# A change to a kernel

A Trainium2 kernel in raw Bass for eight cores. Each change is traced through the code before it is run; then its result is given, and at the end why.

## The inputs

From the reference program:

~~~python
kernel_name = 'mk_seq_postln_d1_jaxref_1024_42c891'
def setup_inputs(seed: int = 0):
    np.random.seed(seed)
    _w = jnp.asarray
    def _L0_attn_setup():
        import jax, jax.numpy as jnp
        import numpy as np
        D_MODEL = 1024
        NUM_HEADS = 16
        HEAD_DIM = D_MODEL // NUM_HEADS
        B, L = (2, 2048)
        key = jax.random.key(seed)
        k1, k2, k3 = jax.random.split(key, 3)
        x = jax.random.normal(k1, (B, L, D_MODEL), dtype=jnp.float32)
        w_qkv = jax.random.normal(k2, (D_MODEL, 3 * D_MODEL), dtype=jnp.float32) / np.sqrt(D_MODEL)
        w_out = jax.random.normal(k3, (D_MODEL, D_MODEL), dtype=jnp.float32) / np.sqrt(D_MODEL)
        return {'x': x, 'w_qkv': w_qkv, 'w_out': w_out}
    _L0_attn_in = _L0_attn_setup()
    def _L0_ffn_setup():
        import jax, jax.numpy as jnp
        import numpy as np
        EPS = 1e-08
        def _ternary_linear(x, w):
            alpha = jnp.mean(jnp.abs(w))
            w_t = jnp.sign(w) * (jnp.abs(w) > 0.5 * alpha).astype(w.dtype)
            w_q = w + jax.lax.stop_gradient(w_t - w)
            d = x.shape[-1]
            rms = jnp.sqrt(jnp.sum(x * x, axis=-1, keepdims=True)) / jnp.sqrt(jnp.asarray(d, x.dtype))
            x_norm = x / (rms + EPS)
            return jnp.einsum('bsd,fd->bsf', x_norm, w_q)
        key = jax.random.key(seed)
        k1, k2, k3 = jax.random.split(key, 3)
        d_model, d_ff = (1024, 4096)
        B, S = (4, 4096)
        x = jax.random.normal(k1, (B, S, d_model), dtype=jnp.float32)
        w_up = jax.random.normal(k2, (d_ff, d_model), dtype=jnp.float32) * 0.02
        w_down = jax.random.normal(k3, (d_model, d_ff), dtype=jnp.float32) * 0.02
        return {'x': x, 'w_up': w_up, 'w_down': w_down}
    _L0_ffn_in = _L0_ffn_setup()
    _d = {
        "L0_attn_x": _L0_attn_in["x"],
        "L0_attn_w_qkv": _L0_attn_in["w_qkv"],
        "L0_attn_w_out": _L0_attn_in["w_out"],
        "L0_ffn_w_up": _L0_ffn_in["w_up"],
        "L0_ffn_w_down": _L0_ffn_in["w_down"],
    }
    _x0 = _d["L0_attn_x"]
    _d["L0_attn_x"] = jax.random.normal(jax.random.fold_in(jax.random.key(seed), 1), (8, 4096, 1024), dtype=_x0.dtype)
    del _x0
    return _d
~~~

## The kernel

This version passes the check below. Parts that the changes do not touch are left out, as marked.

~~~python
from collections import deque
from contextlib import ExitStack
import ml_dtypes
import numpy as np
import concourse.bass as bass
import concourse.mybir as mybir
from concourse.bass_utils import run_bass_kernel_spmd
F32 = mybir.dt.float32
BF16 = mybir.dt.bfloat16
FP8 = mybir.dt.float8e4
AF = mybir.ActivationFunctionType
ALU = mybir.AluOpType
AX = mybir.AxisListType
S = 4096
D = 1024
H = 16
FF = 4096
NP = 8
NCH = 8
NT = 32
NFB = 32
G1 = 4
# ... lines 23 to 25 left out
KV_SLOT = {0: 0, 1: 1, 2: 2, 3: 3, 5: 0, 6: 1, 7: 2, 4: 3}
W_ORDER = [0, 1, 2, 4, 3, 5, 6, 7]
PARKED = 4
SECOND = [5, 6, 7, 4]
NQS = 6
NPB = 5
BATCH = 2
LAG = 2
MM512, MM256, MM128 = 216.0, 112.0, 58.0
QKV_NS = 16 * MM512 + 32 * MM128
class Filler:
    def __init__(self):
        self.gens = deque()
        self.credit = 0.0
        self.done = 0.0
        self.total = 0.0
        self.later = []
    def add(self, *gens):
# ... lines 44 to 46 left out
    def defer(self, pieces, fn):
        self.later.append([pieces, fn])
# ... lines 49 to 88 left out
    rows = [(j, max(0, j - 4 * c), 0) for j in js]
    if len(js) == 2:
        rows[1] = (js[1], 3, -384)
    return rows
class Plan:
    def __init__(self):
        self.rows = []
        self.units = []
        self.fill = {}
        self.turns = [0, 0]
        self.idle = deque([0, 1])
        self.prior = {}
        self.build()
    def put(self, *row):
        self.rows.append(row)
    def take(self, *key):
        k = self.idle.popleft()
        self.turns[k] += 1
        self.fill[key] = (k, self.turns[k])
    def give(self, *key):
        self.idle.append(self.fill[key][0])
    def nth(self, *kinds):
        out = {}
        for row in self.rows:
            if row[0] in kinds:
                out[row[1:]] = len(out) + 1
        return out
    def att_units(self, pairs, c):
        units = [(j,) for j in range(4 * c + 1)]
        units += [(4 * c + 1, 4 * c + 3), (4 * c + 2,)]
        return [(p, c, js) for p in pairs for js in units]
    def build(self):
        put, take, give = self.put, self.take, self.give
# ... lines 122 to 129 stand in the diff
            for part in parts:
                put("load_w", W_ORDER[n], part)
        load_w(0, 1)
# ... lines 133 to 139 left out
        def gemm(part, p, c):
            take(part, p, c)
            for i in range(4):
                put("gemm", part, p, c, i)
                if i < 3:
                    yield 2 * MM512
        def qkv(p, c):
# ... lines 147 to 165 stand in the diff
                put("v_mm", p, c, t4)
                if t4 < 3:
                    yield 8 * MM128
# ... lines 169 to 171 left out
            if p == PARKED:
                put("park_v", c)
            give("v", p, c)
# ... lines 175 to 195 stand in the diff
            self.units.append((p, c, js))
            put("sc", u)
            pend.append(u)
        def emit_pv():
            u = pend.popleft()
            p, c, js = self.units[u]
            put("pv", u)
            pvs[0] += 1
            if js[-1] == 4 * c + 2 and c == NCH - 1:
# ... lines 205 to 210 stand in the diff
                emit_pv()
        def fetch(n):
# ... lines 213 to 262 left out
        def load_q(m):
            if m < len(entries):
                put("load_q", m, *entries[m], len(self.units) if m >= NQS else 0)
        full = sum(4 * c + 2.5 for c in range(NCH))
# ... lines 267 to 270 left out
        work.total = len(order) * QKV_NS
# ... lines 272 to 274 left out
        for p, c, units in first:
            while ("bias", p, c) not in seen:
                work.step()
# ... lines 278 to 284 stand in the diff
            elif p == G1 - 1 and c == NCH - 2:
                while ("bias", 7, 0) not in seen:
                    work.step()
# ... lines 288 to 311 left out
        put("unpark", 2)
        def att_trans(c):
# ... lines 314 to 321 stand in the diff
            return [tile(tt) for tt in range(4)]
        def proj(i):
# ... lines 324 to 337 left out
        def xn_trans(i):
# ... lines 339 to 355 left out
        def sums(s):
# ... lines 357 to 360 left out
        def down(i):
# ... lines 362 to 371 left out
            def normed():
                put("final", i)
# ... lines 374 to 418 stand in the diff
            work.finish()
            if 0 <= half < 16:
                up(half)
class Waits:
    def __init__(self, engine):
        self.engine = engine
        self.met = {}
    def wait_ge(self, sem, value):
        if value > self.met.get(sem.name, 0):
            self.met[sem.name] = value
            self.engine.wait_ge(sem, value)
def turn(sems, n):
    return sems[n % len(sems)], 16 * (n // len(sems) + 1)
def build_program():
# ... lines 433 to 437 left out
    wout_h = nc.dram_tensor("w_out", [D, D], F32, kind="ExternalInput")
    wup_h = nc.dram_tensor("w_up", [NFB, 128, 1024], F32, kind="ExternalInput")
# ... lines 440 to 446 stand in the diff
    wup8_h = nc.dram_tensor("wup8_s", [128, NFB * 1024], FP8)
    wdn8_h = nc.dram_tensor("wdn8_s", [128, NFB * 1024], FP8)
    bf = ml_dtypes.bfloat16
    idn_h = nc.inline_tensor(np.eye(128, dtype=bf), "idn")
    tri_h = nc.inline_tensor(np.triu(np.ones((128, 128), np.float32)).astype(bf),
                             "tri")
    blk_np = np.zeros((128, 128), np.float32)
# ... lines 454 to 461 stand in the diff
    ctx = ExitStack()
    def sb(stack, name, shape, dtype):
        return stack.enter_context(nc.sbuf_tensor(name, shape, dtype))
# ... lines 465 to 471 stand in the diff
        return bass.AP(pw, k, [[3, 128], [0, n]])
# ... lines 473 to 486 stand in the diff
    park.close()
    atto = sb(ctx, "atto", [128, 4, D], BF16)
    one = ExitStack()
    xT = sb(one, "xT", [128, NCH, 8, 512], BF16)
    qt = sb(one, "qt", [128, 2, S], BF16)
    wq = sb(one, "wq", [128, 2, 3, 8, 128], BF16)
    wr = sb(one, "wr", [128, 3, 1024], F32)
    wneg = sb(one, "wneg", [128, 1024], BF16)
# ... lines 495 to 501 stand in the diff
    two = ExitStack()
    wo = sb(two, "wo", [128, 8, D], BF16)
    wup8 = sb(two, "wup8", [128, 16, 8, 128], FP8)
    wdn8 = sb(two, "wdn8", [128, NFB, 1024], FP8)
    hT = sb(two, "hT", [128, NFB, 256], BF16)
# ... lines 507 to 515 stand in the diff
    def keys(p, c, j, h):
        if p == PARKED and c == 0:
# ... lines 518 to 525 left out
    pv = ctx.enter_context(nc.psum_tensor("pv", [128, 2, 512], F32))
    mm = [ctx.enter_context(nc.psum_tensor(f"mm{i}", [128, 512], F32))
          for i in range(2)]
    mmb = [m.bitcast(BF16) for m in mm]
    def sem(name):
        return ctx.enter_context(nc.semaphore(name))
    def sem_ring(name, n):
        return [sem(f"{name}{i}") for i in range(n)]
    filled = sem_ring("filled", 2)
    sc_done, pv_done = sem("sc_done"), sem("pv_done")
# ... lines 536 to 542 stand in the diff
    xn_done, x1_done, y_done = sem("xn_done"), sem("x1_done"), sem("y_done")
    hsq_done, acc_done = sem("hsq_done"), sem("acc_done")
    dve_link = sem("dve_link")
    sq_done, bias_done = sem("sq_done"), sem("bias_done")
    ln1_done, rms_done, ln2_done = sem("ln1_done"), sem("rms_done"), sem("ln2_done")
    pool_link = sem("pool_link")
    const_in = sem("const_in")
# ... lines 550 to 552 left out
    ast_out = sem_ring("ast_out", 2)
    wr_in = sem_ring("wr_in", 3)
    ter_out = sem_ring("ter_out", 2)
    qs_in = sem_ring("qs_in", NQS)
    kpk_out, vpk_out = sem_ring("kpk_out", 2), sem_ring("vpk_out", 2)
    k_in, v_in = sem_ring("k_in", 3), sem_ring("v_in", 3)
    att_in = sem("att_in")
# ... lines 560 to 564 left out
    plan = Plan()
    rows, units, fill, prior = plan.rows, plan.units, plan.fill, plan.prior
    PART = {"q": 0, "k": 1, "v": 2}
    n_w = {key: n - 1 for key, n in plan.nth("load_w").items()}
    n_qst = {key: n - 1 for key, n in plan.nth("q_out").items()
# ... lines 570 to 579 stand in the diff
            n_sq[row[0][0], row[1], row[2]] = len(n_sq) + 1
    pv_at = {units[row[1]]: n + 1 for n, row in
             enumerate(r for r in rows if r[0] == "pv")}
    mask_at, exp_at = {}, {}
    for row in rows:
# ... lines 585 to 590 left out
    with ctx, two, nc.Block("main") as block:
        @block.tensor
        def _(e):
            w = Waits(e)
            atts = 0
            for row in rows:
                kind = row[0]
                if kind == "gemm":
                    part, p, c, i = row[1:]
                    k, n = fill[part, p, c]
# ... lines 601 to 604 left out
                    for ch in (2 * i, 2 * i + 1):
                        w.wait_ge(*turn(x_in, 2 * c + ch // 4))
                        ins = e.matmul(mm[k][:], wt[:, PART[part], ch, :],
                                       xT[:, c, ch, :], start=(ch == 0),
                                       stop=(ch == 7))
                    if i == 3:
                        ins.then_inc(filled[k], 1)
                elif kind == "v_mm":
# ... lines 613 to 618 left out
                    for ch in range(8):
                        ins = e.matmul(mm[k][:, 128 * t4:128 * t4 + 128],
                                       xT[:, c, ch, 128 * t4:128 * t4 + 128],
                                       wt[:, 2, ch, :], start=(ch == 0),
                                       stop=(ch == 7))
# ... lines 624 to 647 stand in the diff
                             stop=True).then_inc(filled[k], 1)
                elif kind == "sc":
                    u = row[1]
                    p, c, js = units[u]
# ... lines 652 to 659 left out
                    if p == PARKED:
                        w.wait_ge(*unparked(k_in, c, js[-1]))
# ... lines 662 to 665 left out
                    for j, r, shift in blocks(c, js):
                        for h in range(2):
                            ins = e.matmul(
# ... lines 669 to 673 left out
                elif kind == "pv":
                    u = row[1]
                    p, c, js = units[u]
# ... lines 677 to 685 left out
                    if js[0] == 0:
                        w.wait_ge(att_done, atts)
                    tail = [4 * c, 4 * c + 1, 4 * c + 2, 4 * c + 2]
                    for j, r, shift in blocks(c, js):
                        for h in range(2):
                            for s in range(r, 4):
                                ins = e.matmul(
# ... lines 693 to 698 left out
                    ins.then_inc(pv_done, 1)
                elif kind == "att_out":
                    atts += 1
                elif kind == "trans":
                    c, tt = row[1:]
# ... lines 704 to 711 stand in the diff
                                          idn[:])
                    ins.then_inc(filled[k], 1)
                elif kind == "proj":
# ... lines 715 to 722 left out
                    for ch in range(4 * half, 4 * half + 4):
                        ins = e.matmul(
# ... lines 725 to 728 left out
                    if half == 1:
                        ins.then_inc(filled[k], 1)
                elif kind == "xn_trans":
# ... lines 732 to 735 left out
                    for ch in range(8):
                        ins = e.transpose(mmb[k][:, 128 * ch:128 * ch + 128],
                                          xn[:, i % 2, 128 * ch:128 * ch + 128],
                                          idn[:])
                    ins.then_inc(filled[k], 1)
                elif kind == "up":
                    s, g = row[1:]
# ... lines 743 to 750 stand in the diff
                            ins = e.matmul(mm[k][:, 256 * b:256 * b + 256],
                                           wup8[:, (2 * g + b) % 16, ch, :],
                                           xnT[:, ch, :], start=(ch == 0),
                                           stop=(ch == 7))
                    ins.then_inc(filled[k], 1)
                elif kind == "sums":
# ... lines 757 to 760 left out
                    for t in range(2):
                        ins = e.matmul(mm[k][:, t:t + 1],
                                       acc[:, 128 * t:128 * t + 128],
                                       onef[:, 0:1], start=True, stop=True)
                    ins.then_inc(filled[k], 1)
                elif kind == "down":
# ... lines 767 to 770 left out
                    for fb in range(4 * f, 4 * f + 4):
# ... lines 772 to 774 left out
                        ins = e.matmul(
# ... lines 776 to 782 left out
        def _(e):
# ... lines 784 to 790 left out
            for row in rows:
# ... lines 792 to 806 left out
                elif kind == "q_out":
# ... lines 808 to 810 left out
                    if p < G1:
                        if prior["qt", p, c] is not None:
                            w.wait_ge(pv_done, prior["qt", p, c])
                        dst = qt[:, p % 2, 512 * c:512 * c + 512]
                    else:
                        i = n_qst[p, c]
                        if i >= 2:
                            w.wait_ge(*turn(q_out, i - 2))
                            old = [x for x in n_qst if n_qst[x] == i - 2][0]
                            w.wait_ge(sq_done, n_sq["q", old[0], old[1]])
                        dst = qst[:, i % 2]
                    e.tensor_copy(dst, mm[k][:]).then_inc(emptied[k], 1)
                elif kind == "v_out":
                    p, c = row[1:]
                    k, n = fill["v", p, c]
                    w.wait_ge(filled[k], n)
                    w.wait_ge(ones_set, 2)
                    if p == PARKED:
                        if c >= 2:
                            w.wait_ge(*turn(vpk_out, c - 2))
                        dst = bass.AP(vpk, c % 2 * 520,
                                      [[2 * 520, 128], [130, 4], [65, 2],
                                       [1, 64]])
                    else:
                        if prior["slot", p, c] is not None:
                            w.wait_ge(pv_done, prior["slot", p, c])
                        dst = bass.AP(vs, (KV_SLOT[p] * NT + 4 * c) * 130,
                                      [[4 * NT * 130, 128], [130, 4], [65, 2],
                                       [1, 64]])
                    e.tensor_copy(
                        dst,
# ... lines 842 to 878 stand in the diff
                    if u in mask_at:
                        n = len(js)
# ... lines 881 to 887 stand in the diff
                                                   [1, 128]]),
                            ALU.mult).then_inc(masked, 1)
                elif kind == "att_out":
                    p, c = row[1:]
                    i = (p * NCH + c) % 2
                    w.wait_ge(pv_done, pv_at[p, c, (4 * c + 2,)])
                    links += 1
                    e.reciprocal(
                        rec[:, i].rearrange("p (h s) -> p h s", h=2),
# ... lines 897 to 920 stand in the diff
                                        [1, 64]]),
                        bass.AP(rec, 8 * i, [[16, 128], [4, 2], [1, 4],
                                             [0, 64]]),
                        ALU.mult).then_inc(att_done, 1)
# ... lines 925 to 931 left out
                elif kind == "thr":
                    k, n = fill["thr",]
                    w.wait_ge(abs_done, 128)
                    e.reduce_sum(thr[:, 0:2],
                                 aas[:].rearrange("p (w n) -> p w n", w=2),
                                 axis=AX.X).then_inc(thr_done, 1)
                    w.wait_ge(filled[k], n)
# ... lines 939 to 982 left out
                elif kind == "proj_out":
# ... lines 984 to 986 left out
                    w.wait_ge(filled[k], n)
# ... lines 988 to 992 left out
                    e.bn_stats(st[:, i % 4, 6 * h:6 * h + 6], yh
                               ).then_inc(dve_link, 1)
                elif kind == "ln1":
                    i = row[1]
                    w.wait_ge(dve_link, links)
                    e.bn_aggr(st[:, i % 4, 12:14], st[:, i % 4, 0:12]
                              ).then_inc(ag1_done, 1)
                elif kind == "normed":
                    i = row[1]
                    s = st[:, i % 4]
                    w.wait_ge(ln1_done, i + 1)
# ... lines 1004 to 1017 stand in the diff
                    w.wait_ge(xn_done, i + 1)
                    e.tensor_scalar(yb[:, i % 4], yb[:, i % 4], s[:, 12:13],
                                    s[:, 18:19], ALU.subtract, ALU.mult
                                    ).then_inc(x1_done, 1)
                elif kind == "xn_trans":
                    i = row[1]
                    k, n = fill["xn_trans", i]
                    w.wait_ge(filled[k], n)
                    if i >= 2:
                        ku, nu = fill["up", i // 2 - 1, 15]
                        w.wait_ge(filled[ku], nu)
# ... lines 1029 to 1117 left out
        def _(e):
            w = Waits(e)
            links = 0
            for row in rows:
                kind = row[0]
                if kind == "load_w":
                    p, part = row[1:]
                    n = W_ORDER.index(p)
                    if n >= 2:
                        k, t = fill["v", W_ORDER[n - 2], NCH - 1]
                        w.wait_ge(filled[k], t)
# ... lines 1129 to 1139 left out
                elif kind in ("k_out", "q_out"):
                    p, c = row[1:]
                    which = kind[0]
# ... lines 1143 to 1149 stand in the diff
                    elif which == "k":
                        src = kt[:, KV_SLOT[p], 512 * c:512 * c + 512]
                    elif p < G1:
                        src = qt[:, p % 2, 512 * c:512 * c + 512]
                    else:
                        src = qst[:, n_qst[p, c] % 2]
                    e.tensor_tensor(sqb[:, 0 if which == "k" else 1], src, src,
# ... lines 1157 to 1172 stand in the diff
                    c = row[1]
                    k, n = fill["v", W_ORDER[-1], c]
                    w.wait_ge(filled[k], n)
# ... lines 1176 to 1180 left out
                elif kind == "ln1":
# ... lines 1182 to 1184 left out
                    e.tensor_scalar(s[:, 14:15], s[:, 13:14], EPS_LN, None,
                                    ALU.add).then_inc(pool_link, 1)
                    w.wait_ge(pool_link, links + 1)
                    e.tensor_tensor(s[:, 15:17], s[:, 13:15], power(0, 2),
                                    ALU.pow).then_inc(pool_link, 1)
                    w.wait_ge(pool_link, links + 2)
                    e.tensor_scalar(s[:, 17:18], s[:, 16:17], EPS_RMS, None,
                                    ALU.mult).then_inc(pool_link, 1)
# ... lines 1193 to 1199 left out
                elif kind == "sums":
# ... lines 1201 to 1204 left out
                    e.tensor_tensor(r[:, 2:4], r[:, 0:2], power(0, 2), ALU.pow
                                    ).then_inc(pool_link, 1)
                    w.wait_ge(pool_link, links + 1)
                    e.tensor_scalar(r[:, 4:6], r[:, 2:4], EPS_RMS, None,
                                    ALU.add).then_inc(pool_link, 1)
                    w.wait_ge(pool_link, links + 2)
# ... lines 1211 to 1213 left out
                elif kind == "ln2":
# ... lines 1215 to 1217 left out
                    e.tensor_scalar(z[:, 14:15], z[:, 13:14], EPS_LN, None,
                                    ALU.add).then_inc(pool_link, 1)
                    links += 1
                    w.wait_ge(pool_link, links)
                    e.tensor_tensor(z[:, 15:16], z[:, 14:15], power(1, 1),
                                    ALU.pow).then_inc(ln2_done, 1)
        @block.sync
# ... lines 1225 to 1231 stand in the diff
                if kind == "q_out":
                    p, c = row[1:]
                    if p >= G1:
# ... lines 1235 to 1237 left out
                        e.dma_start(q_h[p - G1, :, 512 * c:512 * c + 512],
                                    qst[:, i % 2]
# ... lines 1240 to 1253 stand in the diff
                        w.wait_ge(abs_done, 2 * (n - 3) + 2)
                    elif n >= 67:
# ... lines 1256 to 1267 left out
                elif kind == "park_k":
# ... lines 1269 to 1271 left out
                    e.dma_start(k_h[:, 512 * c:512 * c + 512], kpk[:, c % 2]
                                ).then_inc(turn(kpk_out, c)[0], 16)
# ... lines 1274 to 1280 left out
                elif kind == "unpark":
                    i = row[1]
                    a, b = ((0, 4), (0, 8), (8, 32))[i]
                    for c in ((0, 1, 6, 7) if i == 0 else ()):
                        w.wait_ge(*turn(kpk_out, c))
                        w.wait_ge(*turn(vpk_out, c))
                    if i == 0:
                        kd, vd = k0[:], v0[:]
                    else:
                        w.wait_ge(pv_done, att_end(G1 - 1))
# ... lines 1291 to 1296 left out
                elif kind == "load_q":
                    m, c, p, done = row[1:]
                    w.wait_ge(*turn(q_out, n_qst[p, c]))
                    if done > 0:
                        w.wait_ge(sc_done, done)
                    e.dma_start(qs[:, m % NQS],
                                q_h[p - G1, :, 512 * c:512 * c + 512]
# ... lines 1304 to 1311 stand in the diff
                    else:
                        for a in (6, 7):
                            w.wait_ge(*turn(kpk_out, a))
# ... lines 1315 to 1321 stand in the diff
                elif kind == "load_xr":
                    i = row[1]
# ... lines 1324 to 1331 left out
                elif kind == "load_dn":
                    q = row[1]
                    k, n = fill["v", W_ORDER[-1], q + 4]
                    w.wait_ge(filled[k], n)
# ... lines 1336 to 1392 left out
~~~

## The check

Each version is built for the chip and then run in the instruction-level simulator with its race detector on. The run must end, and the outputs must be finite and agree with the reference within bounds. A version can fail by a data race, a semaphore race, a deadlock, NaN or inf, wrong values, a read of memory that it has not written, or a refusal by the build. The simulator fills memory that was never written with NaN and refuses most reads of bytes that still belong to an earlier tile. The race detector takes semaphore waits and drains, with what follows from them, as order. Queue order serves between TensorE's matmuls and transposes, except in the row-tile case below; on another engine it does not order a compute instruction's write after an earlier compute instruction's read, whatever the distance. It also counts as data races, when nothing orders them, two engines on one PSUM bank and 32-partition quadrant, reads included; two matmuls from different row tiles of one tiling mode into one bank and quadrant; and two Pool instructions in which different Q7 cores both read or both write the same 16 partitions, the cores being counted from each operand's start partition. A wait on an engine's compute instruction covers its earlier compute instructions. Most reads of SBUF or PSUM bytes last written under another tensor's name are refused, padding included.

## Change 1, to the kernel above

~~~diff
--- before.py
+++ after.py
@@ -122,8 +122,7 @@
         work = Filler()
         pend = deque()
         seen = set()
-        norm_slot = {}
-        norm_of = {}
+        normed_last = [None]
         slot_end, pair_end = {}, {}
         pvs = [0]
         def load_w(n, *parts):
@@ -147,19 +146,18 @@
             n = W_ORDER.index(p)
             self.prior["slot", p, c] = slot_end.get(KV_SLOT[p])
             yield from gemm("k", p, c)
-            self.prior["sq", "k", p, c] = norm_of.get("k")
+            self.prior["sq", "k", p, c] = normed_last[0]
             put("k_out", p, c)
             if p == PARKED:
                 put("park_k", c)
             give("k", p, c)
-            work.defer(6, lambda: norm(p, c, "k"))
             yield 2 * MM512
             yield from gemm("q", p, c)
-            self.prior["sq", "q", p, c] = norm_of.get("q")
+            self.prior["sq", "q", p, c] = normed_last[0]
             self.prior["qt", p, c] = pair_end.get(p - 2)
             put("q_out", p, c)
             give("q", p, c)
-            work.defer(6, lambda: norm(p, c, "q"))
+            work.defer(7, lambda: norm(p, c))
             yield 2 * MM512
             take("v", p, c)
             for t4 in range(4):
@@ -175,21 +173,16 @@
             yield 8 * MM128
             if p == W_ORDER[-1]:
                 free_x(c)
-        def norm(p, c, w):
-            n = W_ORDER.index(p)
-            i = 2 * (c % 2) + n if n < 2 else (n * NCH + c) % 4
-            self.prior["norm", p, c] = (i, norm_slot.get(i))
-            take("norm", w, p, c)
-            put("norm", w, p, c)
-            give("norm", w, p, c)
-            norm_of[w] = ("norm", w, p, c)
-            if w == "q":
-                work.defer(4, lambda: bound(p, c, i))
-        def bound(p, c, i):
+        def norm(p, c):
+            take("norm", p, c)
+            put("norm", p, c)
+            give("norm", p, c)
+            normed_last[0] = (p, c)
+            work.defer(4, lambda: bound(p, c))
+        def bound(p, c):
             take("bound", p, c)
             put("bound", p, c)
             give("bound", p, c)
-            norm_slot[i] = (p, c)
             seen.add(("bias", p, c))
         def emit_sc(p, c, js):
             u = len(self.units)
@@ -205,6 +198,14 @@
                 slot_end[KV_SLOT[p]] = pair_end[p] = pvs[0]
             if js[-1] == 4 * c + 2:
                 put("att_out", p, c)
+                outs[c] += 1
+                load_att()
+        outs, next_att = [0] * NCH, [0, 0]
+        def load_att():
+            c = next_att[0]
+            if c < NCH and outs[c] == NP and next_att[1] == c:
+                put("load_att", c)
+                next_att[0] += 1
         def drain(lag, more):
             while pend and len(pend) > lag + more * (
                     self.units[pend[0]][2][0] == 0):
@@ -278,7 +279,6 @@
             if p == G1 - 1 and c == NCH - 1:
                 while ("q_out", 7, 1) not in self.rows:
                     work.step()
-                put("load_att", 0)
                 for m in range(4, NQS):
                     load_q(m)
                 units = self.att_units(SECOND, 0) + units
@@ -314,8 +314,9 @@
             def tile(tt):
                 take("trans", c, tt)
                 put("trans", c, tt)
-                if tt == 3 and c + 1 < NCH:
-                    put("load_att", c + 1)
+                if tt == 3:
+                    next_att[1] += 1
+                    load_att()
                 put("trans_out", c, tt)
                 give("trans", c, tt)
                 yield 8 * MM128
@@ -374,45 +375,47 @@
                 if i + 4 < NT:
                     put("load_xr", i + 4)
             work.defer(4, normed)
+        todo = deque(u for c in range(1, NCH)
+                     for u in self.att_units(SECOND, c))
+        filler = [0.0, 0.0] + [
+            32 * MM512 + 16 * MM128 + (s % 2 == 0) * 32 * MM128
+            + (s > 2) * (60 + 128 * MM512) for s in range(2, 16)]
+        share = len(todo) / sum(filler)
+        owed = 0.0
         for s in range(2, 19):
-            gens, late, total = [], [], 0.0
+            gens, late = [], []
             half = s - 2
             prev = s - 3
             trans = []
             if s % 2 == 0 and 0 <= half < 16:
                 trans = att_trans(half // 2)
-                total += 32 * MM128
             if 0 <= prev < 16:
                 gens.append(woven(down(2 * prev), 3, sums(prev), *trans))
-                total += 60 + 64 * MM512
             else:
                 gens += trans
             if 0 <= half < 16:
                 gens += [proj(2 * half), proj(2 * half + 1)]
-                total += 32 * MM512
                 trans = [xn_trans(2 * half), xn_trans(2 * half + 1)]
-                total += 16 * MM128
             else:
                 trans = []
             if 0 <= prev < 16:
                 gens.append(woven(down(2 * prev + 1), 5, *trans))
-                total += 64 * MM512
             else:
                 late = trans
             work.add(*gens)
             if s < 16:
-                c = s // 2
-                units = self.att_units(SECOND, c)
-                m = len(units) // 2
-                units = units[:m] if s % 2 == 0 else units[m:]
-                pace = total / len(units)
+                owed += share * filler[s]
+                count = 2 * round(owed / 2) if s < 15 else len(todo)
+                owed -= count
+                units = [todo.popleft() for _ in range(count)]
+                pace = filler[s] / len(units)
                 if s == 2:
                     pace *= 2.0
                 for n in range(0, len(units), 2):
-                    for unit in units[n:n + 2]:
-                        emit_sc(*unit)
-                        if unit[2] == (4 * c + 2,):
-                            load_q(4 * c + SECOND.index(unit[0]) + NQS)
+                    for p, c, js in units[n:n + 2]:
+                        emit_sc(p, c, js)
+                        if js == (4 * c + 2,):
+                            load_q(4 * c + SECOND.index(p) + NQS)
                     work.pull(pace * len(units[n:n + 2]))
                     drain(LAG, 1)
                 work.add(*late)
@@ -440,7 +443,7 @@
     wdn_h = nc.dram_tensor("w_down", [NFB, 128, 1024], F32,
                            kind="ExternalInput")
     out_h = nc.dram_tensor("out", [S, D], F32, kind="ExternalOutput")
-    att_h = nc.dram_tensor("att_s", [S, 128 * G1], BF16)
+    att_h = nc.dram_tensor("att_s", [S, D], BF16)
     q_h = nc.dram_tensor("q_s", [G2, 128, S], BF16)
     k_h = nc.dram_tensor("k_s", [128, S], BF16)
     v_h = nc.dram_tensor("v_s", [128, NT * 130], BF16)
@@ -454,8 +457,6 @@
     blk_np[0:64, 0:64] = 1.0
     blk_np[64:128, 64:128] = 1.0
     blk_h = nc.inline_tensor(blk_np.astype(bf), "blk")
-    o64_h = nc.inline_tensor(np.full((128, 128), 1.0 / 64.0, np.float32)
-                             .astype(bf), "o64")
     onef_h = nc.inline_tensor(np.ones((128, 128), np.float32), "onef")
     pw_h = nc.inline_tensor(np.tile(np.array([[0.5, -0.5, -1.0]],
                                              np.float32), (128, 1)), "pw")
@@ -465,7 +466,6 @@
     idn = sb(ctx, "idn_s", [128, 128], BF16)
     tri = sb(ctx, "tri_s", [128, 128], BF16)
     blk = sb(ctx, "blk_s", [128, 128], BF16)
-    o64 = sb(ctx, "o64_s", [128, 128], BF16)
     onef = sb(ctx, "onef_s", [128, 128], F32)
     pw = sb(ctx, "pw_s", [128, 3], F32)
     def power(k, n):
@@ -473,14 +473,16 @@
     aas = sb(ctx, "aas", [128, 128], F32)
     thr = sb(ctx, "thr", [128, 8], F32)
     bias = sb(ctx, "bias", [128, 64], F32)
-    nrm = sb(ctx, "nrm", [128, 4, 4], F32)
-    nrb = sb(ctx, "nrb", [128, 4, 2], BF16)
-    kmx = sb(ctx, "kmx", [128, 64], F32)
+    kx = sb(ctx, "kx", [128, 64, 2], BF16)
+    qx = sb(ctx, "qx", [128, 64, 2], BF16)
+    knew = sb(ctx, "knew", [128, 2, 2], BF16)
+    mx = sb(ctx, "mx", [128, 4, 10], F32)
     rec = sb(ctx, "rec", [128, 2, 8], F32)
     kt = sb(ctx, "kt", [128, 4, S], BF16)
     vs = sb(ctx, "vs", [128, 4, NT, 130], BF16)
     pb = sb(ctx, "pb", [128, NPB, 2, 512], BF16)
     qs = sb(ctx, "qs", [128, NQS, 512], BF16)
+    ast = sb(ctx, "ast", [128, 2, 4, 128], BF16)
     park = ExitStack()
     kpk = sb(park, "kpk", [128, 2, 512], BF16)
     vpk = sb(park, "vpk", [128, 2, 4, 130], BF16)
@@ -495,7 +497,6 @@
     wter = sb(one, "wter", [128, 2, 1024], FP8)
     qst = sb(one, "qst", [128, 2, 512], BF16)
     sqb = sb(one, "sqb", [128, 2, 512], BF16)
-    ast = sb(one, "ast", [128, 2, 4, 128], BF16)
     k0 = sb(one, "k0", [128, 512], BF16)
     v0 = sb(one, "v0", [128, 4, 130], BF16)
     one.close()
@@ -507,9 +508,11 @@
     aT = sb(two, "aT", [128, 8, 512], BF16)
     xnT = sb(two, "xnT", [128, 8, 256], BF16)
     yb = sb(two, "yb", [128, 4, D], F32)
+    turns = ExitStack()
+    acc = sb(turns, "acc", [128, 512], F32)
+    hsq = sb(turns, "hsq", [128, 512], F32)
+    turns.close()
     xn = sb(two, "xn", [128, 2, D], BF16)
-    acc = sb(two, "acc", [128, 512], F32)
-    hsq = sb(two, "hsq", [128, 512], F32)
     st = sb(two, "st", [128, 4, 20], F32)
     st2 = sb(two, "st2", [128, 4, 16], F32)
     rr = sb(two, "rr", [128, 2, 8], F32)
@@ -536,7 +539,7 @@
     emptied = sem_ring("emptied", 2)
     exp_done = sem("exp_done")
     ones_set, masked, att_done = sem("ones_set"), sem("masked"), sem("att_done")
-    kmx_done, nrb_done = sem("kmx_done"), sem("nrb_done")
+    kx_done, prod_done = sem("kx_done"), sem("prod_done")
     abs_done, thr_done = sem("abs_done"), sem("thr_done")
     neg_done, ter_done = sem("neg_done"), sem("ter_done")
     ag1_done, ag2_done = sem("ag1_done"), sem("ag2_done")
@@ -570,10 +573,9 @@
              if key[0] >= G1}
     n_qst = {key: i for i, key in enumerate(n_qst)}
     n_att = plan.nth("att_out")
-    n_ast = {key: i for i, key in enumerate(k for k in n_att if k[0] < G1)}
     n_bias = plan.nth("bound")
-    n_kmx = {key: i + 1 for i, key in
-             enumerate(r[2:] for r in rows if r[0] == "norm" and r[1] == "k")}
+    bias_order = list(n_bias)
+    n_kx = plan.nth("norm")
     n_sq = {}
     for row in rows:
         if row[0] in ("k_out", "q_out"):
@@ -624,24 +626,35 @@
                     if t4 == 3:
                         ins.then_inc(filled[k], 1)
                 elif kind == "norm":
-                    which, p, c = row[1:]
-                    k, n = fill["norm", which, p, c]
-                    w.wait_ge(const_in, 96)
-                    w.wait_ge(sq_done, n_sq[which, p, c])
+                    p, c = row[1:]
+                    k, n = fill["norm", p, c]
+                    w.wait_ge(const_in, 80)
+                    w.wait_ge(sq_done, n_sq["q", p, c])
                     w.wait_ge(emptied[k], n - 1)
-                    e.matmul(mm[k][:], blk[:], sqb[:, 0 if which == "k" else 1],
-                             start=True, stop=True).then_inc(filled[k], 1)
+                    for v in range(8):
+                        ins = e.matmul(
+                            mm[k][:, 2 * v:2 * v + 2],
+                            sqb[:, v // 4,
+                                128 * (v % 4):128 * (v % 4) + 128],
+                            bass.AP(blk, 0, [[128, 128], [64, 2]]),
+                            start=True, stop=True)
+                    ins.then_inc(filled[k], 1)
                 elif kind == "bound":
                     p, c = row[1:]
                     k, n = fill["bound", p, c]
-                    w.wait_ge(nrb_done, n_bias[p, c])
+                    col = p * NCH + c
+                    w.wait_ge(kx_done, n_kx[p, c])
                     w.wait_ge(emptied[k], n - 1)
-                    i = prior["norm", p, c][0]
-                    e.matmul(mm[k][:, 0:1], o64[:], nrb[:, i, 0:1], start=True,
-                             stop=True).then_inc(filled[k], 1)
+                    for v in range(4):
+                        ins = e.matmul(
+                            mm[k][:, 128 * v:128 * v + 128],
+                            bass.AP((kx, qx)[v // 2], 2 * col + v % 2,
+                                    [[128, 128], [0, 128]]),
+                            idn[:], start=True, stop=True)
+                    ins.then_inc(filled[k], 1)
                 elif kind == "thr":
                     k, n = fill["thr",]
-                    w.wait_ge(const_in, 96)
+                    w.wait_ge(const_in, 80)
                     w.wait_ge(thr_done, 1)
                     w.wait_ge(emptied[k], n - 1)
                     e.matmul(mm[k][:, 0:2], onef[:], thr[:, 0:2], start=True,
@@ -704,8 +717,6 @@
                     k, n = fill["trans", c, tt]
                     w.wait_ge(emptied[k], n - 1)
                     w.wait_ge(att_in, 16 * (c + 1))
-                    w.wait_ge(att_done, max(n_att[p, c]
-                                            for p in range(G1, NP)))
                     for ch in range(8):
                         ins = e.transpose(mmb[k][:, 128 * ch:128 * ch + 128],
                                           atto[:, tt, 128 * ch:128 * ch + 128],
@@ -743,8 +754,8 @@
                     k, n = fill["up", s, g]
                     w.wait_ge(emptied[k], n - 1)
                     for i in (2 * s, 2 * s + 1):
-                        kx, nx = fill["xn_trans", i]
-                        w.wait_ge(emptied[kx], nx)
+                        ki, ni = fill["xn_trans", i]
+                        w.wait_ge(emptied[ki], ni)
                     w.wait_ge(*turn(up_in, 8 * s + g // 2))
                     for b in range(2):
                         for ch in range(8):
@@ -842,37 +853,39 @@
                         mm[k][:].rearrange("p (t h e) -> p t h e", t=4, e=64)
                     ).then_inc(emptied[k], 1)
                 elif kind == "norm":
-                    which, p, c = row[1:]
-                    k, n = fill["norm", which, p, c]
-                    i, old = prior["norm", p, c]
-                    j = 0 if which == "k" else 1
+                    p, c = row[1:]
+                    k, n = fill["norm", p, c]
                     col = p * NCH + c
+                    kq = mm[k][:, 0:16].rearrange("p (w t h) -> p w h t", w=2,
+                                                  h=2)
                     w.wait_ge(filled[k], n)
-                    if old is not None:
-                        w.wait_ge(bias_done, n_bias[old])
-                    e.reduce_max(nrm[:, i, j:j + 1], mm[k][:], axis=AX.X
+                    links += 1
+                    e.reduce_max(knew[:, c % 2], kq[:, 0], axis=AX.X
+                                 ).then_inc(dve_link, 1)
+                    e.reduce_max(qx[:, col], kq[:, 1], axis=AX.X
                                  ).then_inc(emptied[k], 1)
-                    w.wait_ge(emptied[k], n)
-                    if which == "k":
-                        if c == 0:
-                            e.tensor_copy(kmx[:, col:col + 1], nrm[:, i, 0:1]
-                                          ).then_inc(kmx_done, 1)
-                        else:
-                            e.tensor_max(kmx[:, col:col + 1],
-                                         kmx[:, col - 1:col], nrm[:, i, 0:1]
-                                         ).then_inc(kmx_done, 1)
-                        w.wait_ge(kmx_done, n_kmx[p, c])
-                    else:
-                        e.tensor_mul(nrb[:, i, 0:1], nrm[:, i, 1:2],
-                                     kmx[:, col:col + 1]
-                                     ).then_inc(nrb_done, 1)
+                    w.wait_ge(dve_link, links)
+                    w.wait_ge(kx_done, n_kx[p, c] - 1)
+                    if c == 0:
+                        e.tensor_copy(kx[:, col], knew[:, c % 2]
+                                      ).then_inc(kx_done, 1)
+                    else:
+                        e.tensor_max(kx[:, col], kx[:, col - 1],
+                                     knew[:, c % 2]).then_inc(kx_done, 1)
                 elif kind == "bound":
                     p, c = row[1:]
                     k, n = fill["bound", p, c]
-                    i = prior["norm", p, c][0]
+                    i = n_bias[p, c] - 1
+                    m = mx[:, i % 4]
                     w.wait_ge(filled[k], n)
-                    e.tensor_copy(nrm[:, i, 2:3], mm[k][:, 0:1]
-                                  ).then_inc(emptied[k], 1)
+                    if i >= 4:
+                        w.wait_ge(bias_done, i - 3)
+                    e.reduce_max(m[:, 0:4],
+                                 mm[k][:].rearrange("p (v n) -> p v n", n=128),
+                                 axis=AX.X).then_inc(emptied[k], 1)
+                    w.wait_ge(emptied[k], n)
+                    e.tensor_mul(m[:, 4:6], m[:, 0:2], m[:, 2:4]
+                                 ).then_inc(prod_done, 1)
                 elif kind == "sc":
                     u = row[1]
                     c, js = units[u][1:]
@@ -881,7 +894,7 @@
                         off = 0 if n == 2 else 128 * (js[0] - 4 * c)
                         m = pb[:, u % NPB, :, off:off + 128 * n].rearrange(
                             "p h (n q) -> p h n q", q=128)
-                        w.wait_ge(const_in, 96)
+                        w.wait_ge(const_in, 80)
                         w.wait_ge(exp_done, u + 1)
                         e.tensor_tensor(
                             m, m, bass.AP(tri, 0, [[128, 128], [0, 2], [0, n],
@@ -897,24 +910,11 @@
                         bass.AP(pv, 64, [[1024, 128], [512, 2], [66, 4]])
                     ).then_inc(dve_link, 1)
                     w.wait_ge(dve_link, links)
-                    if p < G1:
-                        a = n_ast[p, c]
-                        if a >= 2:
-                            w.wait_ge(*turn(ast_out, a - 2))
-                        dst = bass.AP(ast, 512 * (a % 2),
-                                      [[1024, 128], [64, 2], [128, 4],
-                                       [1, 64]])
-                    else:
-                        if c > 0:
-                            k, n = fill["trans", c - 1, 3]
-                            w.wait_ge(filled[k], n)
-                        else:
-                            for a in (6, 7):
-                                w.wait_ge(*turn(kpk_out, a))
-                                w.wait_ge(*turn(vpk_out, a))
-                            w.wait_ge(sq_done, n_sq["k", PARKED, 7])
-                        dst = bass.AP(atto, 128 * p, [[4 * D, 128], [64, 2],
-                                                      [D, 4], [1, 64]])
+                    a = n_att[p, c] - 1
+                    if a >= 2:
+                        w.wait_ge(*turn(ast_out, a - 2))
+                    dst = bass.AP(ast, 512 * (a % 2),
+                                  [[1024, 128], [64, 2], [128, 4], [1, 64]])
                     e.tensor_tensor(
                         dst,
                         bass.AP(pv, 0, [[1024, 128], [512, 2], [66, 4],
@@ -1004,14 +1004,14 @@
                     if i >= 2:
                         k, n = fill["xn_trans", i - 2]
                         w.wait_ge(filled[k], n)
+                        k, n = fill["sums", i // 2 - 1]
+                        w.wait_ge(filled[k], n)
                     else:
                         for a in (1, 2):
                             w.wait_ge(*turn(q_out, len(n_qst) - a))
-                            w.wait_ge(*turn(ast_out, len(n_ast) - a))
                         w.wait_ge(sq_done, len(n_sq))
-                        for which in "kq":
-                            k, n = fill["norm", which, W_ORDER[-1], NCH - 1]
-                            w.wait_ge(filled[k], n)
+                        k, n = fill["norm", W_ORDER[-1], NCH - 1]
+                        w.wait_ge(filled[k], n)
                     e.tensor_scalar(xn[:, i % 2], yb[:, i % 4], s[:, 12:13],
                                     s[:, 19:20], ALU.subtract, ALU.mult
                                     ).then_inc(xn_done, 1)
@@ -1143,7 +1143,7 @@
                     k, n = fill[which, p, c]
                     w.wait_ge(emptied[k], n)
                     if prior["sq", which, p, c] is not None:
-                        kn, nn = fill[prior["sq", which, p, c]]
+                        kn, nn = fill[("norm", *prior["sq", which, p, c])]
                         w.wait_ge(filled[kn], nn)
                     if which == "k" and p == PARKED:
                         src = kpk[:, c % 2]
@@ -1157,16 +1157,18 @@
                                     ALU.mult).then_inc(sq_done, 1)
                 elif kind == "bound":
                     p, c = row[1:]
-                    k, n = fill["bound", p, c]
-                    i = prior["norm", p, c][0]
                     col = p * NCH + c
-                    w.wait_ge(const_in, 96)
-                    w.wait_ge(emptied[k], n)
-                    links += 1
-                    e.tensor_tensor(nrm[:, i, 3:4], nrm[:, i, 2:3], pw[:, 0:1],
-                                    ALU.pow).then_inc(pool_link, 1)
-                    w.wait_ge(pool_link, links)
-                    e.tensor_scalar(bias[:, col:col + 1], nrm[:, i, 3:4],
+                    m = mx[:, (n_bias[p, c] - 1) % 4]
+                    w.wait_ge(const_in, 80)
+                    w.wait_ge(prod_done, n_bias[p, c])
+                    e.tensor_tensor(m[:, 6:7], m[:, 4:5], m[:, 5:6], ALU.add
+                                    ).then_inc(pool_link, 1)
+                    w.wait_ge(pool_link, links + 1)
+                    e.tensor_tensor(m[:, 8:9], m[:, 6:7], power(0, 1), ALU.pow
+                                    ).then_inc(pool_link, 1)
+                    w.wait_ge(pool_link, links + 2)
+                    links += 2
+                    e.tensor_scalar(bias[:, col:col + 1], m[:, 8:9],
                                     -0.125 * 1.01, 30.0, ALU.mult, ALU.add
                                     ).then_inc(bias_done, 1)
                 elif kind == "load_wo":
@@ -1225,7 +1227,7 @@
         def _(e):
             w = Waits(e)
             for dst, src in ((idn, idn_h), (tri, tri_h), (blk, blk_h),
-                             (o64, o64_h), (onef, onef_h), (pw, pw_h)):
+                             (onef, onef_h), (pw, pw_h)):
                 e.dma_start(dst[:], src[:]).then_inc(const_in, 16)
             for row in rows:
                 kind = row[0]
@@ -1240,14 +1242,12 @@
                                     ).then_inc(turn(q_out, i)[0], 16)
                 elif kind == "att_out":
                     p, c = row[1:]
-                    if p < G1:
-                        a = n_ast[p, c]
-                        w.wait_ge(att_done, n_att[p, c])
-                        e.dma_start(
-                            att_h[512 * c:512 * c + 512,
-                                  128 * p:128 * p + 128]
-                            .rearrange("(s q) d -> q s d", q=128),
-                            ast[:, a % 2]).then_inc(turn(ast_out, a)[0], 16)
+                    a = n_att[p, c] - 1
+                    w.wait_ge(att_done, a + 1)
+                    e.dma_start(
+                        att_h[512 * c:512 * c + 512, 128 * p:128 * p + 128]
+                        .rearrange("(s q) d -> q s d", q=128),
+                        ast[:, a % 2]).then_inc(turn(ast_out, a)[0], 16)
                 elif kind == "wt_load":
                     n = row[1]
                     if 3 <= n < 67:
@@ -1304,8 +1304,8 @@
                                 ).then_inc(turn(qs_in, m)[0], 16)
                 elif kind == "load_att":
                     c = row[1]
-                    for p in range(G1):
-                        w.wait_ge(*turn(ast_out, n_ast[p, c]))
+                    for p in range(NP):
+                        w.wait_ge(*turn(ast_out, n_att[p, c] - 1))
                     if c > 0:
                         k, n = fill["trans", c - 1, 3]
                         w.wait_ge(filled[k], n)
@@ -1315,7 +1315,7 @@
                             w.wait_ge(*turn(vpk_out, a))
                         w.wait_ge(sq_done, n_sq["k", PARKED, 7])
                     e.dma_start(
-                        atto[:, :, 0:128 * G1],
+                        atto[:],
                         att_h[512 * c:512 * c + 512]
                         .rearrange("(s q) d -> q s d", q=128)
                     ).then_inc(att_in, 16)
~~~

### Trace

1. Hunks, in order.
 - Plan: `norm_slot`/`norm_of` become `normed_last`. One `norm(p, c)` per chunk, deferred 7 after `q_out`; `bound` deferred 4 after it.
 - `emit_pv`/`load_att`: counts `outs[c]`, places the atto load. The fixed `load_att` rows go.
 - Second phase: one `todo` of units shared out by `filler`.
 - DRAM and constants: `att_h` becomes [S, D]; `o64` goes; `const_in` 96 becomes 80.
 - SBUF: `nrm`, `nrb`, `kmx` go; `kx`, `qx`, `knew`, `mx` come. `ast` moves out of `one`. `acc`/`hsq` share bytes with `xn`.
 - Semaphores: `kx_done`, `prod_done`; `n_ast` becomes `n_att`.
 - PE, DVE, Pool and SP bodies of norm, bound, att_out, normed, load_att.

2. Is `sqb` overwritten before norm reads it? A qkv is 12 pieces: k 1-4 (`k_out` in 4), q 5-8 (`q_out` in 8), v 9-12. Norm, deferred 7 from piece 8, falls about piece 14 or 15; the next `k_out` is in piece 16. The countdown code is left out. On this count norm (p,c) precedes the next `k_out`, whose `prior["sq"]` names it, and Pool waits `filled[kn]` for it. PE waits `sq_done` at `n_sq["q", p, c]`; the k square is earlier on Pool, so it is covered.

3. Norm matmuls. The stationary operand is `sqb[:, v // 4, 128-slice]`, [128,128]; the moving operand is columns 0 and 64 of `blk`, the two head indicators. Output is [128,2] at columns 2v, 16 in all. Does `start=True` eight times in one bank hurt? It clears bits, not data (the Trainium skill, PSUM page), and nothing here accumulates. `(w t h)` with w=2, t=4, h=2 matches v = 4w+t. The reduce over t gives [128,2] into `knew` and `qx`. Whether the builder objects to a bf16 output of a max reduce is not shown; a max accumulates no sum.

4. Does `knew[:, c % 2]` meet an unordered earlier read? Adjacent norms such as (0,0) and (1,0) may use one slot, and DVE waits `kx_done` only after writing `knew`. PE orders it: `bound` n-1 waits `kx_done` n-1, and norm n comes about 12 pieces after norm n-1 while its bound comes 4 after. So the norm n matmul is behind that wait, and DVE's `wait_ge(filled[k], n)` inherits it. Closed. `kx[:, col - 1]` is covered by `wait_ge(kx_done, n_kx[p, c] - 1)`.

5. Bound. `bass.AP((kx, qx)[v // 2], 2 * col + v % 2, [[128, 128], [0, 128]])`: row length 64*2 = 128, correct. With `idn` moving, every output partition holds the value of all 128 tokens, so the reduce gives four maxima. `qx` is written before the `kx_done` instruction on DVE, so PE's wait covers it. `m[:, 4:6]` = k max × q max per head; Pool adds them and takes the root. The old form summed the products over 128 partitions by 1/64, 64 per head: the same bound. Rounding to bf16 only shifts the common softmax bias.

6. `mx` slots: i=4 waits `bias_done` 1, which is user 0; i=63 waits 60, user 59. Pool waits `prod_done`, then links+1 and links+2, then `links += 2`: two increments, two counted. `norm` and `bound` each give one `filled` and one `emptied` increment per take. `links` in DVE norm matches one `dve_link` increment.

7. Constants: five DMAs, 5*16 = 80, and every shown wait says 80. PE's `up` renames its local `kx` to `ki`, so the tensor is not shadowed.

8. SBUF layout. In `one`: xT 65536, qt to 81920, wq to 94208, wr to 106496, wneg to 108544, wter to 110592, qst to 112640, sqb to 114688, k0 to 115712, v0 to 116752. In `two`: wo 16384, wup8 to 32768, wdn8 to 65536, hT to 81920, aT to 90112, xnT to 94208, yb to 110592, xn to 114688, then st, st2, rr to 115328. The larger stack falls from 119424 to 116752, while ctx grows by 2048 for `ast` plus about 90. Space shrinks.

9. `xn` lies exactly on qst and sqb; normed with i<2 waits the last `q_out`, `sq_done` and the last norm. `ast` is no longer underneath, so dropping its wait is right. `st`, `st2`, `rr` now lie on k0. Is its read finished? k0 is read by the PE `sc` units of (4,0), emitted in the first phase. The first `st` write is `bn_stats` after `wait_ge(filled[k], n)` of a later `proj` on PE, so it is ordered. v0 ends up uncovered.

10. `acc` is xn slot 0 and `hsq` xn slot 1 (2048 bytes each). Writes in up(h): up waits `emptied` of both xn_trans of h, so xn has been read. Rewriting xn for i = 2h+2 and 2h+3 waits `fill["sums", i // 2 - 1]`, which is sums h. In Plan, sums(prev) stands in the first generator, ahead of proj, so that wait looks backwards in the rows. The per-half setup of `acc` and the `acc_done` wait of sums are left out; a sum per half has to be restarted each half.

11. Does the new sharing put trans(c) ahead of its attention? `todo` holds 16c+12 units per c, 532 in all; cumulative 28, 72, 132, 208, 300, 408, 532. Filler is 9696 for s=2, 35548 for odd s, 37404 for even s, total 482956; shares 10.7, 39.2, 41.2. Emitted by the end of s=3: 50 (28 needed before trans(1) at s=4). By s=7: 210 (132 needed). By s=13: 452 (408 needed). s=15 takes all the rest. Every c below 7 finishes earlier than needed. For c=7 the tail ends with the same units at the same s as before; the code that empties the last pending units is left out.

12. `load_att`: c=0 is placed when its eighth att_out appears, since the SECOND units of chunk 0 precede those of (3,7). For c≥1 it needs `outs[c] == NP` and trans(c-1, 3) placed, whichever is later; both call sites test it. All its SP waits (`ast_out` of eight pairs, `filled` of trans) are for earlier rows, so SP makes no cycle. `att_in` 16(c+1) now covers the whole of `atto`; the next load waits trans(c,3), so loads never share the semaphore in flight. Chunk 0 still waits the kpk/vpk output and the last parked square, whose bytes atto covers.

13. `ast`: DVE for a waits `turn(ast_out, a - 2)`, the DMA that read this slot; SP waits `att_done` a+1. DMA a+2 cannot start before DMA a has landed, so each ring count is unambiguous. The DRAM read of `att_h` waits for the full increments of all eight writers, which is the ordering the Trainium skill's DMA page asks for. Shapes are [128,4,128] out and [128,4,1024] back.

14. `load_q` keeps its index 4c + SECOND.index(p) + NQS and its `done` count, so only the pace changes. Emitting units earlier is guarded by the same qs, k and bias waits.

15. Weighing: no fault follows from the printed lines. The riskiest new access is the shared `xn`/`acc`/`hsq` bytes, closed by `k, n = fill["sums", i // 2 - 1]` with its wait, and by the up matmul's wait on both xn_trans. The residue is the unseen defer countdown, the unseen start of `acc`, and the bf16 reduce output. The forecast is a pass.

Verdict before the run: it passes the check (chance of passing: 77 in 100).

### Result

The version passed the check. It also gave the right result on a Trainium2 chip.

## Why change 1 passed

A near version failed with a data race:

~~~text
PsumBankConflict: PSUM bank conflict (core 0): PE WRITE(pv) and the earlier DVE READ(pv) both use PSUM bank 4, partitions 0-31, and nothing orders them: the earlier instruction is DVE instruction #5 and engine PE is only synchronized with DVE instructions through #4.
Prior Instruction I-24435 : DVE TensorReduce out=[dt.bfloat16@kx_set:[[128, 128], [1, 2]]] in=[dt.float32@pv_set+264:[[1024, 128], [1, 2], [2, 4]]] op=AluOpType.max axis=AxisListType.X  update:S[kx_done]++1
[cut]
~~~

From that version to this one (the hunks that bear on the fault; 8 others are left out):

~~~diff
--- before.py
+++ after.py
@@ -30,6 +30,4 @@
 NQS = 6
 NPB = 5
-NSLOT = 15
-NCOL = 264
 BATCH = 2
 LAG = 2
@@ -179,13 +174,10 @@
             if p == W_ORDER[-1]:
                 free_x(c)
-        def norm(p, c, w):
-            put("norm", w, p, c)
-            norm_of[w] = (w, p, c)
-            if w == "k":
-                slot = self.nslot[p, c] = len(self.nslot) % NSLOT
-                assert clears[0] > used.get(slot, -1)
-                used[slot] = clears[0]
-            else:
-                work.defer(5, lambda: bound(p, c))
+        def norm(p, c):
+            take("norm", p, c)
+            put("norm", p, c)
+            give("norm", p, c)
+            normed_last[0] = (p, c)
+            work.defer(4, lambda: bound(p, c))
         def bound(p, c):
             take("bound", p, c)
@@ -585,12 +576,5 @@
     n_bias = plan.nth("bound")
     bias_order = list(n_bias)
-    n_sums = plan.nth("norm")
-    n_kx = {key: i + 1 for i, key in
-            enumerate(r[2:] for r in rows if r[0] == "norm" and r[1] == "k")}
-    n_qx = {key: i + 1 for i, key in
-            enumerate(r[2:] for r in rows if r[0] == "norm" and r[1] == "q")}
-    pair_order = list(n_kx)
-    def sum_cols(which, p, c):
-        return NCOL + 16 * plan.nslot[p, c] + (8 if which == "q" else 0)
+    n_kx = plan.nth("norm")
     n_sq = {}
     for row in rows:
@@ -647,19 +627,17 @@
                         ins.then_inc(filled[k], 1)
                 elif kind == "norm":
-                    which, p, c = row[1:]
-                    n = n_kx[p, c] - 1 - NSLOT
-                    w.wait_ge(sq_done, n_sq[which, p, c])
-                    if n >= 0:
-                        w.wait_ge(kx_done, n_kx[pair_order[n]])
-                        w.wait_ge(qx_done, n_qx[pair_order[n]])
-                    col = sum_cols(which, p, c)
-                    for t in range(4):
+                    p, c = row[1:]
+                    k, n = fill["norm", p, c]
+                    w.wait_ge(const_in, 80)
+                    w.wait_ge(sq_done, n_sq["q", p, c])
+                    w.wait_ge(emptied[k], n - 1)
+                    for v in range(8):
                         ins = e.matmul(
-                            pv[:, 0, col + 2 * t:col + 2 * t + 2],
-                            sqb[:, 0 if which == "k" else 1,
-                                128 * t:128 * t + 128],
+                            mm[k][:, 2 * v:2 * v + 2],
+                            sqb[:, v // 4,
+                                128 * (v % 4):128 * (v % 4) + 128],
                             bass.AP(blk, 0, [[128, 128], [64, 2]]),
-                            start=False, stop=True, skip_group_check=True)
-                    ins.then_inc(sums_done, 1)
+                            start=True, stop=True)
+                    ins.then_inc(filled[k], 1)
                 elif kind == "bound":
                     p, c = row[1:]
@@ -877,22 +854,21 @@
                     ).then_inc(emptied[k], 1)
                 elif kind == "norm":
-                    which, p, c = row[1:]
+                    p, c = row[1:]
+                    k, n = fill["norm", p, c]
                     col = p * NCH + c
-                    new = bass.AP(pv, sum_cols(which, p, c),
-                                  [[1024, 128], [1, 2], [2, 4]])
-                    w.wait_ge(sums_done, n_sums[row[1:]])
-                    if which == "q":
-                        e.reduce_max(qx[:, col], new, axis=AX.X
-                                     ).then_inc(qx_done, 1)
-                    elif c == 0:
-                        e.reduce_max(kx[:, col], new, axis=AX.X
-                                     ).then_inc(kx_done, 1)
-                    else:
-                        links += 1
-                        w.wait_ge(kx_done, n_kx[p, c] - 1)
-                        e.reduce_max(knew[:, c % 2], new, axis=AX.X
-                                     ).then_inc(dve_link, 1)
-                        w.wait_ge(dve_link, links)
-                        w.wait_ge(kx_done, n_kx[p, c - 1])
+                    kq = mm[k][:, 0:16].rearrange("p (w t h) -> p w h t", w=2,
+                                                  h=2)
+                    w.wait_ge(filled[k], n)
+                    links += 1
+                    e.reduce_max(knew[:, c % 2], kq[:, 0], axis=AX.X
+                                 ).then_inc(dve_link, 1)
+                    e.reduce_max(qx[:, col], kq[:, 1], axis=AX.X
+                                 ).then_inc(emptied[k], 1)
+                    w.wait_ge(dve_link, links)
+                    w.wait_ge(kx_done, n_kx[p, c] - 1)
+                    if c == 0:
+                        e.tensor_copy(kx[:, col], knew[:, c % 2]
+                                      ).then_inc(kx_done, 1)
+                    else:
                         e.tensor_max(kx[:, col], kx[:, col - 1],
                                      knew[:, c % 2]).then_inc(kx_done, 1)
~~~

The tightest place is PSUM. Each norm's sums are written by the TensorEngine and read by the VectorEngine, and the checker's stated rule allows only one of the two on a bank and 32-partition quadrant at a time, unless ordered. The PSUM page says the same of trn2.

The near version put all sums in `pv`, at `sum_cols(which, p, c)`, in slots 16 columns apart. Its matmul waited for `kx_done` and `qx_done` only `if n >= 0`, with `n = n_kx[p, c] - 1 - NSLOT`: for the first pair that is 1 - 1 - 15 = -15, so no wait. That protects a slot, not the bank. The message's reader is the reduce into `kx` from `pv_set+264`, slot 0, and the TensorEngine knew VectorEngine work only through #4, not #5. The unordered write is likely the q sums of the same pair, at column 272; the message does not name it.

Here norm takes an `mm` buffer. `w.wait_ge(emptied[k], n - 1)` stands before the eight matmuls, and `w.wait_ge(filled[k], n)` before the reads. `emptied[k]` is raised by the second reduce, into `qx`, and a wait on it covers the earlier reduce into `knew`. The next writer of that bank therefore waits for both reads.

The trace in hindsight. The forecast was right. Step 6 comes nearest to the deciding place: "`norm` and `bound` each give one `filled` and one `emptied` increment per take". It does not quote `w.wait_ge(emptied[k], n - 1)` or say that the `qx` reduce covers the `knew` reduce, and step 15 ranks the `xn`/`acc`/`hsq` bytes first instead. Recounted: 532 units, filler 482956, 50 units by s=3 and 452 by s=13. Steps 2 and 4 rest on the unseen defer countdown, step 10 on the unseen start of `acc`, and step 11 on the unseen tail. The pass settles these for this build, and the bf16 output of the max reduce too.

To carry over. When small matmul results move between PSUM tensors, check that each TensorEngine write waits for every earlier VectorEngine read of the same bank and quadrant. A wait that guards only reuse of the same columns leaves the bank unordered.
